# A change to a kernel

A Trainium2 kernel in Tile for eight cores. Each change is traced through the code before it is run; then its result is given, and at the end why.

## The inputs

From the reference program:

~~~python
kernel_name = 'mk_flamingo_gated_d1_seqx_r4_aeed24'
~~~

The reference program's inputs, by name, type and shape, before any split over the cores:

~~~text
x: bfloat16 [16, 256, 256]
ctx_1024: bfloat16 [16, 256, 256]
g_xattn: bfloat16 [1]
g_ffn: bfloat16 [1]
L0_xattn_w_q: bfloat16 [256, 256]
L0_xattn_b_q: bfloat16 [256]
L0_xattn_w_k: bfloat16 [256, 256]
L0_xattn_b_k: bfloat16 [256]
L0_xattn_w_v: bfloat16 [256, 256]
L0_xattn_b_v: bfloat16 [256]
L0_xattn_w_o: bfloat16 [256, 256]
L0_xattn_b_o: bfloat16 [256]
L0_ffn_conf_w: bfloat16 [8, 256]
L0_ffn_conf_b: bfloat16 [8]
L0_ffn_gate_w: bfloat16 [8, 1024, 256]
L0_ffn_up_w: bfloat16 [8, 1024, 256]
L0_ffn_down_w: bfloat16 [8, 256, 1024]
L0_ffn_wealth: bfloat16 [8]
~~~

## The kernel

This version passes the check below.

~~~python
import concourse.bass as bass
import concourse.tile as tile
from concourse import dve_ops, mybir
BF = mybir.dt.bfloat16
F32 = mybir.dt.float32
F16 = mybir.dt.float16
ENGS = [mybir.EngineType.PE, mybir.EngineType.Activation, mybir.EngineType.DVE]
I32 = mybir.dt.int32
U32 = mybir.dt.uint32
ALU = mybir.AluOpType
ACTF = mybir.ActivationFunctionType
AX = mybir.AxisListType
PSUM = bass.MemoryType.PSUM
GROUPS = [list(range(8))]
ALL8 = ("core_a", "core_b", "hbm")
def input_shard_spec():
    return {
        "x": (ALL8, None, None),
        "ctx_1024": (ALL8, None, None),
        "L0_ffn_gate_w": (None, ALL8, None),
        "L0_ffn_up_w": (None, ALL8, None),
        "L0_ffn_down_w": (None, None, ALL8),
    }
def kernel(tc, ins, outs):
    nc = tc.nc
    from contextlib import ExitStack
    with ExitStack() as es:
        sb = es.enter_context(tc.tile_pool(name="sb", bufs=1))
        wk = es.enter_context(tc.tile_pool(name="wk", bufs=2))
        es1 = es.enter_context(ExitStack())
        p1 = es1.enter_context(tc.tile_pool(name="p1", bufs=1))
        def row(ap):
            return ap.rearrange("(o n) -> o n", o=1)
        x_sb = sb.tile([128, 4, 256], BF, name="x_sb")
        ctx_sb = p1.tile([128, 4, 256], BF, name="ctx_sb")
        nc.sync.dma_start(out=x_sb[:], in_=ins["x"][:].rearrange("b (t p) d -> p (b t) d", p=128))
        nc.scalar.dma_start(out=ctx_sb[:], in_=ins["ctx_1024"][:].rearrange("b (t p) d -> p (b t) d", p=128))
        wnat = {}
        for i, n in enumerate(("q", "k", "v", "o")):
            wnat[n] = p1.tile([128, 2, 256], BF, name=f"wnat_{n}")
            eng = nc.sync if i % 2 == 0 else nc.scalar
            eng.dma_start(out=wnat[n][:], in_=ins[f"L0_xattn_w_{n}"][:].rearrange("(o p) d -> p o d", p=128))
        brow = {}
        for n in ("q", "k"):
            brow[n] = sb.tile([1, 16, 32], BF, name=f"brow_{n}")
            nc.vector.memset(brow[n][:], 0.0)
            if n == "k":
                nc.vector.memset(brow[n][:, :, 16:17], 1.0)
            nc.sync.dma_start(out=brow[n][:, :, 0:16], in_=row(ins[f"L0_xattn_b_{n}"][:]).rearrange("o (h d) -> o h d", d=16))
        for n in ("v", "o"):
            brow[n] = sb.tile([1, 256], BF, name=f"brow_{n}")
            nc.sync.dma_start(out=brow[n][:], in_=row(ins[f"L0_xattn_b_{n}"][:]))
        gate_sb = p1.tile([128, 8, 256], BF, name="gate_sb")
        up_sb = p1.tile([128, 8, 256], BF, name="up_sb")
        down_sb = p1.tile([128, 8, 2, 128], BF, name="down_sb")
        nc.sync.dma_start(out=gate_sb[:], in_=ins["L0_ffn_gate_w"][:].rearrange("e p d -> p e d"))
        nc.scalar.dma_start(out=up_sb[:], in_=ins["L0_ffn_up_w"][:].rearrange("e p d -> p e d"))
        nc.sync.dma_start(out=down_sb[:], in_=ins["L0_ffn_down_w"][:].rearrange("e (o p) i -> p e o i", p=128))
        misc = sb.tile([1, 32], BF, name="misc")
        nc.sync.dma_start(out=misc[:, 0:1], in_=row(ins["g_xattn"][:]))
        nc.sync.dma_start(out=misc[:, 1:2], in_=row(ins["g_ffn"][:]))
        nc.sync.dma_start(out=misc[:, 8:16], in_=row(ins["L0_ffn_conf_b"][:]))
        nc.sync.dma_start(out=misc[:, 16:24], in_=row(ins["L0_ffn_wealth"][:]))
        conf_sb = sb.tile([8, 256], BF, name="conf_sb")
        nc.sync.dma_start(out=conf_sb[:], in_=ins["L0_ffn_conf_w"][:])
        identf = sb.tile([128, 128], F32, name="identf")
        ident = sb.tile([128, 128], BF, name="ident")
        nc.gpsimd.memset(identf[:], 0.0)
        nc.gpsimd.affine_select(out=identf[:], in_=identf[:], compare_op=ALU.not_equal, fill=1.0, base=0, pattern=[[-1, 128]], channel_multiplier=1)
        nc.vector.tensor_copy(out=ident[:], in_=identf[:])
        ones = sb.tile([1, 256], BF, name="ones")
        nc.vector.memset(ones[:], 1.0)
        onesf = sb.tile([1, 128], F32, name="onesf")
        nc.vector.memset(onesf[:], 1.0)
        miscf = sb.tile([1, 32], F32, name="miscf")
        nc.vector.tensor_copy(out=miscf[:, 0:2], in_=misc[:, 0:2])
        nc.vector.tensor_copy(out=miscf[:, 8:24], in_=misc[:, 8:24])
        zeros = sb.tile([1, 512], BF, name="zeros")
        nc.gpsimd.memset(zeros[:], 0.0)
        mhalf = sb.tile([128, 1], F32, name="mhalf")
        nc.vector.memset(mhalf[:], -0.5)
        iota8 = sb.tile([128, 4, 2, 8], F32, name="iota8")
        nc.gpsimd.iota(iota8[:], pattern=[[0, 4], [0, 2], [1, 8]], base=0, channel_multiplier=0, allow_small_or_imprecise_dtypes=True)
        slots = sb.tile([128, 1024], F16, name="slots")
        nc.gpsimd.iota(slots[:], pattern=[[1, 1024]], base=1, channel_multiplier=0, allow_small_or_imprecise_dtypes=True)
        onesb = sb.tile([128, 128], BF, name="onesb")
        nc.gpsimd.memset(onesb[:], 1.0)
        tri = sb.tile([128, 128], BF, name="tri")
        nc.gpsimd.affine_select(out=tri[:], in_=onesb[:], compare_op=ALU.is_gt, fill=0.0, base=0, pattern=[[1, 128]], channel_multiplier=-1)
        all_w = [sb.tile([128, 8, 1536], BF, name=f"all_w{k}") for k in range(4)]
        with tc.tile_pool(name="ps1", bufs=1, space=PSUM) as ps:
            def pE():
                return ps.tile([128, 1024], F32, name="pE", tag="E", bufs=2)
            def pM(shape=(128, 512), dt=F32):
                return ps.tile(list(shape), dt, name="pM", tag="M", bufs=2)
            def pA(shape, dt=F32):
                return ps.tile(list(shape), dt, name="pA", tag="A", bufs=1)
            def pT(shape, dt=BF):
                return ps.tile(list(shape), dt, name="pT", tag="T", bufs=1)
            wT = {}
            for n in ("q", "k", "v", "o"):
                pt = pM((128, 2, 256), BF)
                for ib in range(2):
                    for ob in range(2):
                        nc.tensor.transpose(pt[:, ib, ob * 128:(ob + 1) * 128], wnat[n][:, ob, ib * 128:(ib + 1) * 128], ident[:])
                if n in ("q", "k"):
                    wT[n] = sb.tile([128, 2, 16, 32], BF, name=f"wT_{n}")
                    nc.gpsimd.memset(wT[n][:], 0.0)
                    nc.vector.tensor_copy(out=wT[n][:, :, :, 0:16], in_=pt[:].rearrange("p i (h d) -> p i h d", d=16))
                else:
                    wT[n] = sb.tile([128, 2, 256], BF, name=f"wT_{n}")
                    nc.vector.tensor_copy(out=wT[n][:], in_=pt[:])
            gps = pT((128, 2), F32)
            nc.tensor.matmul(gps[:], lhsT=onesf[:], rhs=miscf[:, 0:2], start=True, stop=True)
            tg = sb.tile([128, 2], F32, name="tg")
            nc.scalar.activation(out=tg[:], in_=gps[:], func=ACTF.Tanh)
            def layernorm(src_tile, t, dst):
                st = wk.tile([128, 6], F32, name="ln_st", tag="ln_st")
                mv = wk.tile([128, 2], F32, name="ln_mv", tag="ln_mv")
                rs = wk.tile([128, 1], F32, name="ln_rs", tag="ln_rs")
                nc.vector.bn_stats(out=st[:], in_=src_tile[:, t, :])
                nc.vector.bn_aggr(out=mv[:], in_=st[:])
                nc.vector.tensor_scalar(rs[:], mv[:, 1:2], 1e-5, None, ALU.add)
                nc.gpsimd.tensor_tensor(out=rs[:], in0=rs[:], in1=mhalf[:], op=ALU.pow)
                nc.vector.tensor_scalar(dst, src_tile[:, t, :], mv[:, 0:1], rs[:], ALU.subtract, ALU.mult)
            xn = sb.tile([128, 4, 256], BF, name="xn")
            xnT, ctxT, qp, kp, va = [], [], [], [], []
            for b in range(2):
                pt = pM((128, 2, 256), BF)
                for qt in range(2):
                    layernorm(x_sb, 2 * b + qt, xn[:, 2 * b + qt, :])
                    for ib in range(2):
                        nc.tensor.transpose(pt[:, ib, qt * 128:(qt + 1) * 128], xn[:, 2 * b + qt, ib * 128:(ib + 1) * 128], ident[:])
                xt = p1.tile([128, 2, 256], BF, name=f"xnT{b}")
                nc.scalar.copy(out=xt[:], in_=pt[:])
                pt = pM((128, 2, 256), BF)
                for qt in range(2):
                    for ib in range(2):
                        nc.tensor.transpose(pt[:, ib, qt * 128:(qt + 1) * 128], ctx_sb[:, 2 * b + qt, ib * 128:(ib + 1) * 128], ident[:])
                ct = p1.tile([128, 2, 256], BF, name=f"ctxT{b}")
                nc.vector.tensor_copy(out=ct[:], in_=pt[:])
                def proj(n, src):
                    pe = pE()
                    for g in range(4):
                        o = pe[:, g * 256:(g + 1) * 256]
                        for ib in range(2):
                            nc.tensor.matmul(o, lhsT=wT[n][:, ib, g * 4:(g + 1) * 4, :].rearrange("p h d -> p (h d)"), rhs=src[:, ib, :], start=(ib == 0), stop=False)
                        nc.tensor.matmul(o, lhsT=brow[n][:, g * 4:(g + 1) * 4, :].rearrange("p h d -> p (h d)"), rhs=ones[:], start=False, stop=True)
                    return pe
                pe = proj("q", xt)
                q = p1.tile([128, 4, 256], BF, name=f"qp{b}")
                nc.scalar.activation(out=q[:].rearrange("p g n -> p (g n)"), in_=pe[:], func=ACTF.Copy, scale=0.25)
                pe = proj("k", ct)
                k = p1.tile([128, 4, 256], BF, name=f"kp{b}")
                nc.vector.tensor_copy(out=k[:].rearrange("p g n -> p (g n)"), in_=pe[:])
                v = p1.tile([128, 2, 16, 17], BF, name=f"va{b}")
                nc.gpsimd.memset(v[:, :, :, 16:17], 1.0)
                pv = pM((128, 2, 256))
                for kt in range(2):
                    for ib in range(2):
                        nc.tensor.matmul(pv[:, kt, :], lhsT=ct[:, ib, kt * 128:(kt + 1) * 128], rhs=wT["v"][:, ib, :], start=(ib == 0), stop=False)
                    nc.tensor.matmul(pv[:, kt, :], lhsT=ones[:, 0:128], rhs=brow["v"][:], start=False, stop=True)
                nc.scalar.copy(out=v[:, :, :, 0:16], in_=pv[:].rearrange("p t (h d) -> p t h d", d=16))
                xnT.append(xt); ctxT.append(ct); qp.append(q); kp.append(k); va.append(v)
            my_w = [p1.tile([128, 1536], BF, name=f"my_w{k}") for k in range(4)]
            for e in range(8):
                pt = pM((128, 768), BF)
                for ib in range(2):
                    nc.tensor.transpose(pt[:, ib * 128:(ib + 1) * 128], gate_sb[:, e, ib * 128:(ib + 1) * 128], ident[:])
                    nc.tensor.transpose(pt[:, 256 + ib * 128:256 + (ib + 1) * 128], up_sb[:, e, ib * 128:(ib + 1) * 128], ident[:])
                    nc.tensor.transpose(pt[:, 512 + ib * 128:512 + (ib + 1) * 128], down_sb[:, e, ib, :], ident[:])
                nc.vector.tensor_copy(out=my_w[e // 2][:, (e % 2) * 768:(e % 2 + 1) * 768], in_=pt[:])
            with tc.collective(replica_groups=GROUPS, shared_outs=[w[:] for w in all_w], sems=4) as cc:
                for k in range(4):
                    inc = cc.remote_dma_broadcast_einops(all_w[k][:], my_w[k][:], remote_sem=cc.sems[k], repeat="R p f -> S p R f")
                    cc.wait_inc(cc.sems[k], inc, acquire=[all_w[k][:]])
            x1 = sb.tile([128, 4, 256], F32, name="x1")
            for b in range(2):
                mpad = p1.tile([128, 2, 16, 32], BF, name=f"mpad{b}")
                nc.gpsimd.memset(mpad[:], 0.0)
                att = p1.tile([128, 2, 256], BF, name=f"att{b}")
                for g in range(4):
                    for j in range(4):
                        h = g * 4 + j
                        pm = pM((128, 2, 256))
                        r = slice(32 * j, 32 * j + 32)
                        for qt in range(2):
                            nc.tensor.matmul(pm[:, qt, :], lhsT=qp[b][r, g, qt * 128:(qt + 1) * 128], rhs=kp[b][r, g, :], start=True, stop=True)
                        nc.vector.tensor_reduce(out=mpad[:, :, h, 16:17].rearrange("p t o -> p (t o)"), in_=pm[:], axis=AX.X, op=ALU.max, negate=True)
                    mt = pT((128, 256))
                    for qt in range(2):
                        nc.tensor.transpose(mt[:, qt * 128:(qt + 1) * 128], mpad[:, qt, g * 4:(g + 1) * 4, :].rearrange("p h d -> p (h d)"), ident[:])
                    qa = wk.tile([128, 256], BF, name="qa", tag="qa")
                    nc.vector.tensor_tensor(out=qa[:], in0=mt[:], in1=qp[b][:, g, :], op=ALU.add)
                    pa = pA((128, 2, 4, 17))
                    for jp in range(2):
                        pe = pE()
                        pev = pe[:].rearrange("p (j k q) -> p j k q", j=2, k=2)
                        for jj in range(2):
                            r = slice(32 * (2 * jp + jj), 32 * (2 * jp + jj) + 32)
                            for kb in range(2):
                                nc.tensor.matmul(pev[:, jj, kb, :], lhsT=kp[b][r, g, kb * 128:(kb + 1) * 128], rhs=qa[r, :], start=True, stop=True)
                        pt_ = wk.tile([128, 2, 2, 256], BF, name="pexp", tag="pexp", bufs=3)
                        nc.scalar.activation(out=pt_[:].rearrange("p j k q -> p (j k q)"), in_=pe[:], func=ACTF.Exp)
                        for jj in range(2):
                            j = 2 * jp + jj
                            for qt in range(2):
                                for kb in range(2):
                                    nc.tensor.matmul(pa[:, qt, j, :], lhsT=pt_[:, jj, kb, qt * 128:(qt + 1) * 128], rhs=va[b][:, kb, g * 4 + j, :], start=(kb == 0), stop=(kb == 1))
                    rc = wk.tile([128, 2, 4, 1], F32, name="rc", tag="rc")
                    nc.vector.reciprocal(out=rc[:], in_=pa[:, :, :, 16:17])
                    for qt in range(2):
                        nc.vector.tensor_tensor(
                            out=att[:, qt, g * 64:(g + 1) * 64].rearrange("p (h d) -> p h d", d=16),
                            in0=pa[:, qt, :, 0:16], in1=rc[:, qt].to_broadcast([128, 4, 16]), op=ALU.mult)
                pt = pM((128, 2, 256), BF)
                for qt in range(2):
                    for ib in range(2):
                        nc.tensor.transpose(pt[:, ib, qt * 128:(qt + 1) * 128], att[:, qt, ib * 128:(ib + 1) * 128], ident[:])
                aT = wk.tile([128, 2, 256], BF, name="aT", tag="aT")
                nc.scalar.copy(out=aT[:], in_=pt[:])
                po = pM((128, 2, 256))
                for qt in range(2):
                    for ib in range(2):
                        nc.tensor.matmul(po[:, qt, :], lhsT=aT[:, ib, qt * 128:(qt + 1) * 128], rhs=wT["o"][:, ib, :], start=(ib == 0), stop=False)
                    nc.tensor.matmul(po[:, qt, :], lhsT=ones[:, 0:128], rhs=brow["o"][:], start=False, stop=True)
                nc.vector.scalar_tensor_tensor(out=x1[:, 2 * b:2 * b + 2, :], in0=po[:], scalar=tg[:, 0:1], in1=x_sb[:, 2 * b:2 * b + 2, :], op0=ALU.mult, op1=ALU.add)
            xf = p1.tile([128, 4, 256], F32, name="xf")
            xb = sb.tile([128, 4, 256], BF, name="xb")
            xTf = p1.tile([128, 2, 512], F32, name="xTf")
            for t in range(4):
                layernorm(x1, t, xf[:, t, :])
                nc.scalar.copy(out=xb[:, t, :], in_=xf[:, t, :])
                pt = pM((128, 2, 128))
                for ib in range(2):
                    nc.tensor.transpose(pt[:, ib, :], xf[:, t, ib * 128:(ib + 1) * 128], identf[:])
                nc.vector.tensor_copy(out=xTf[:, :, t * 128:(t + 1) * 128], in_=pt[:])
            conf_f = sb.tile([8, 256], F32, name="conf_f")
            nc.vector.tensor_copy(out=conf_f[:], in_=conf_sb[:])
            pc = pT((128, 2, 8), F32)
            for ib in range(2):
                nc.tensor.transpose(pc[:, ib, :], conf_f[:, ib * 128:(ib + 1) * 128], identf[0:8, 0:8])
            confT = sb.tile([128, 2, 8], F32, name="confT")
            nc.vector.tensor_copy(out=confT[:], in_=pc[:])
            pw = pT((128, 8), F32)
            nc.tensor.matmul(pw[:], lhsT=onesf[:], rhs=miscf[:, 16:24], start=True, stop=True)
            wealth = sb.tile([128, 8], F32, name="wealth")
            nc.vector.tensor_copy(out=wealth[:], in_=pw[:])
            pl = pA((128, 4, 8))
            for t in range(4):
                for ib in range(2):
                    nc.tensor.matmul(pl[:, t, :], lhsT=xTf[:, ib, t * 128:(t + 1) * 128], rhs=confT[:, ib, :], start=(ib == 0), stop=False)
                nc.tensor.matmul(pl[:, t, :], lhsT=onesf[:], rhs=miscf[:, 8:16], start=False, stop=True)
            bids = sb.tile([128, 4, 8], F32, name="bids")
            nc.scalar.activation(out=bids[:], in_=pl[:], func=ACTF.Tanh, scale=0.5)
            nc.vector.tensor_scalar(bids[:], bids[:], 0.5, 0.5, ALU.mult, ALU.add)
            nc.vector.tensor_tensor(out=bids[:], in0=bids[:], in1=wealth[:].rearrange("p (o e) -> p o e", o=1).to_broadcast([128, 4, 8]), op=ALU.mult)
            top = sb.tile([128, 4, 8], F32, name="top")
            idx = sb.tile([128, 4, 8], U32, name="idx")
            for t in range(4):
                nc.vector.max(out=top[:, t, :], in_=bids[:, t, :])
                nc.vector.max_index(out=idx[:, t, :], in_max=top[:, t, :], in_values=bids[:, t, :])
            dw = sb.tile([128, 4, 1], F32, name="dw")
            w12 = sb.tile([128, 4, 2], F32, name="w12")
            nc.vector.tensor_tensor(out=dw[:], in0=top[:, :, 1:2], in1=top[:, :, 0:1], op=ALU.subtract)
            nc.scalar.activation(out=dw[:], in_=dw[:], func=ACTF.Exp)
            idxf = sb.tile([128, 4, 2, 1], F32, name="idxf")
            nc.vector.tensor_copy(out=idxf[:], in_=idx[:, :, 0:2].rearrange("p t (k o) -> p t k o", o=1))
            oh = sb.tile([128, 4, 2, 8], BF, name="oh")
            nc.vector.tensor_tensor(out=oh[:], in0=iota8[:], in1=idxf[:].to_broadcast([128, 4, 2, 8]), op=ALU.is_equal)
            sel = sb.tile([128, 4, 8], BF, name="sel")
            nc.vector.tensor_tensor(out=sel[:], in0=oh[:, :, 0, :], in1=oh[:, :, 1, :], op=ALU.add)
            before = sb.tile([128, 4, 8], BF, name="before")
            pre = sb.tile([128, 4, 16], BF, name="pre")
            to = sb.tile([128, 2, 8], BF, name="to")
            nc.gpsimd.memset(before[:, 0, :], 0.0)
            nc.gpsimd.memset(pre[:], 0.0)
            for t in range(3):
                nc.vector.tensor_tensor(out=before[:, t + 1, :], in0=before[:, t, :], in1=sel[:, t, :], op=ALU.add)
            nc.vector.tensor_tensor(out=to[:, 0, :], in0=before[:, 3, :], in1=sel[:, 3, :], op=ALU.add)
            nc.vector.tensor_tensor(out=pre[:, 0, 8:16], in0=before[:, 3, :], in1=sel[:, 3, :], op=ALU.add)
            nc.vector.tensor_tensor(out=pre[:, 1, 8:16], in0=pre[:, 0, 7:15], in1=pre[:, 0, 6:14], op=ALU.add)
            nc.vector.tensor_tensor(out=pre[:, 2, 8:16], in0=pre[:, 1, 8:16], in1=pre[:, 1, 6:14], op=ALU.add)
            nc.vector.tensor_tensor(out=to[:, 1, :], in0=pre[:, 2, 8:16], in1=pre[:, 2, 4:12], op=ALU.add)
            pns = pT((128, 16), F32)
            nc.tensor.matmul(pns[:], lhsT=onesb[:], rhs=to[:].rearrange("p a e -> p (a e)"), start=True, stop=True)
            prk = pA((128, 4, 8))
            nc.tensor.matmul(prk[:].rearrange("p t e -> p (t e)"), lhsT=tri[:], rhs=sel[:].rearrange("p t e -> p (t e)"), start=True, stop=False)
            nc.tensor.matmul(prk[:].rearrange("p t e -> p (t e)"), lhsT=onesb[:], rhs=before[:].rearrange("p t e -> p (t e)"), start=False, stop=True)
            ns = sb.tile([128, 16], I32, name="ns")
            nc.vector.tensor_scalar(ns[:, 0:8], pns[:, 0:8], 1.0, None, ALU.max)
            nc.vector.tensor_copy(out=ns[:, 8:16], in_=pns[:, 8:16])
            rk = sb.tile([128, 4, 8], F32, name="rk")
            nc.vector.scalar_tensor_tensor(out=rk[:], in0=prk[:], scalar=1.0, in1=sel[:], op0=ALU.add, op1=ALU.mult)
            base = sb.tile([128, 1, 8], F32, name="base")
            nc.vector.tensor_copy(out=base[:, 0, :], in_=pns[:, 8:16])
            place = sb.tile([128, 4, 1, 8], F32, name="place")
            nc.vector.tensor_tensor(out=place[:, :, 0, :], in0=rk[:], in1=base[:].to_broadcast([128, 4, 8]), op=ALU.add)
            prod = sb.tile([128, 4, 2, 8], F32, name="prod")
            pos = sb.tile([128, 4, 2], F32, name="pos")
            nc.vector.tensor_tensor(out=prod[:], in0=oh[:], in1=place[:].to_broadcast([128, 4, 2, 8]), op=ALU.mult)
            nc.vector.tensor_reduce(out=pos[:], in_=prod[:], axis=AX.X, op=ALU.add)
            nc.vector.tensor_scalar(w12[:, :, 0:1], dw[:], 1.0, None, ALU.add)
            nc.vector.reciprocal(out=w12[:, :, 0:1], in_=w12[:, :, 0:1])
            nc.vector.tensor_tensor(out=w12[:, :, 1:2], in0=dw[:], in1=w12[:, :, 0:1], op=ALU.mult)
            nc.vector.tensor_scalar(w12[:], w12[:], tg[:, 1:2], None, ALU.mult)
        es1.close()
        p2 = es.enter_context(tc.tile_pool(name="p2", bufs=1, reuse_waits="tile"))
        w2 = es.enter_context(tc.tile_pool(name="w2", bufs=2, reuse_waits="tile"))
        order = es.enter_context(tc.manual_schedule(engines=set(ENGS)))
        why = "counts of 512 tokens, clamped to 1 or more, and their prefix sums"
        def load(i, lim, engines):
            return list(nc.values_load_multi_w_load_instructions(ns[0:1, 4 * i:4 * i + 4], engines=engines, min_val=lim[0], max_val=lim[1], skip_runtime_bounds_check_because=why)[1])
        num = load(0, (1, 512), ENGS) + load(1, (1, 512), ENGS)
        regs = {}
        for eng in (nc.vector, nc.tensor, nc.scalar):
            regs[eng] = [eng.shape_register(e) for e in range(8)]
            for e in range(0, 8, 4):
                eng.move_shape(regs[eng][e:e + 4], [[(1, num[e + i])] for i in range(4)])
        with tc.tile_pool(name="ps2", bufs=1, space=PSUM, reuse_waits="tile") as ps:
            ya = p2.tile([128, 1536], BF, name="ya")
            yb = p2.tile([128, 1536], BF, name="yb")
            picks, xgs = {}, {}
            yps = ps.tile([128, 2, 512], F32, name="yps", tag="y", bufs=1)
            for ob in range(2):
                nc.tensor.matmul(yps[:, ob, :], lhsT=zeros[:, 0:128], rhs=zeros[:], start=True, stop=True)
            def shaped(ap, eng, e):
                return ap.shape_from_register(regs[eng][e])
            def mark(e):
                picks[e] = w2.tile([128, 4, 512], BF, name="picks", tag="picks")
                for t in range(4):
                    nc.vector.tensor_scalar(shaped(picks[e][:, t, :], nc.vector, e), shaped(slots[:, 0:512], nc.vector, e), rk[:, t, e:e + 1], None, ALU.is_equal)
            def gather(e):
                px = [ps.tile([128, 512], F32, name="px", tag=tg_, bufs=3) for tg_ in "gu"]
                for t in range(4):
                    for ib in range(2):
                        nc.tensor.matmul(shaped(px[ib][:], nc.tensor, e), lhsT=xb[:, t, ib * 128:(ib + 1) * 128], rhs=shaped(picks[e][:, t, :], nc.tensor, e), start=(t == 0), stop=(t == 3))
                xgs[e] = w2.tile([128, 2, 512], BF, name="xg", tag="xg")
                nc.scalar.activation(out=shaped(xgs[e][:, 0, :], nc.scalar, e), in_=shaped(px[0][:], nc.scalar, e), func=ACTF.Copy)
                nc.vector.tensor_copy(out=shaped(xgs[e][:, 1, :], nc.vector, e), in_=shaped(px[1][:], nc.vector, e))
            wsel = p2.tile([128, 4, 1024], BF, name="wsel")
            wselT = p2.tile([128, 8, 512], BF, name="wselT")
            def weigh(t):
                half = w2.tile([128, 2, 1024], BF, name="half", tag="half", bufs=2)
                for k in range(2):
                    nc.gpsimd.tensor_scalar(half[:, k, :], slots[:], pos[:, t, k:k + 1], w12[:, t, k:k + 1], ALU.is_equal, ALU.mult)
                nc.gpsimd.tensor_tensor(out=wsel[:, t, :], in0=half[:, 0, :], in1=half[:, 1, :], op=ALU.add)
            def turn(c):
                pt = ps.tile([128, 512], BF, name="pwT", tag="g", bufs=3)
                for t in range(4):
                    nc.tensor.transpose(pt[:, t * 128:(t + 1) * 128], wsel[:, t, c * 128:(c + 1) * 128], ident[:])
                nc.scalar.copy(out=wselT[:, c, :], in_=pt[:])
            mark(0)
            off = load(2, (0, 1024), ENGS[1:]) + load(3, (0, 1024), ENGS[1:])
            gather(0)
            for t in range(4):
                weigh(t)
            pend = []
            def down(e, r, h):
                k, eo = e // 2, (e % 2) * 768
                for ob in range(2):
                    nc.tensor.matmul(shaped(yps[:, ob, :], nc.tensor, e), lhsT=all_w[k][:, r, eo + 512 + ob * 128:eo + 512 + (ob + 1) * 128], rhs=shaped(h[:], nc.tensor, e), start=(r == 0), stop=(r == 7))
                if r == 7:
                    nc.scalar.copy(out=ya[:, bass.ds(off[e], 512)], in_=yps[:, 0, :])
                    nc.vector.tensor_copy(out=yb[:, bass.ds(off[e], 512)], in_=yps[:, 1, :])
            for e in range(8):
                k, eo = e // 2, (e % 2) * 768
                for r in range(8):
                    pg = ps.tile([128, 512], F32, name="pg", tag="g", bufs=3)
                    pu = ps.tile([128, 512], F32, name="pu", tag="u", bufs=3)
                    for ib in range(2):
                        nc.tensor.matmul(shaped(pg[:], nc.tensor, e), lhsT=all_w[k][:, r, eo + ib * 128:eo + (ib + 1) * 128], rhs=shaped(xgs[e][:, ib, :], nc.tensor, e), start=(ib == 0), stop=(ib == 1))
                    for ib in range(2):
                        nc.tensor.matmul(shaped(pu[:], nc.tensor, e), lhsT=all_w[k][:, r, eo + 256 + ib * 128:eo + 256 + (ib + 1) * 128], rhs=shaped(xgs[e][:, ib, :], nc.tensor, e), start=(ib == 0), stop=(ib == 1))
                    sg = w2.tile([128, 512], BF, name="sg", tag="sg", bufs=4)
                    nc.scalar.activation(out=shaped(sg[:], nc.scalar, e), in_=shaped(pg[:], nc.scalar, e), func=ACTF.Silu)
                    h = w2.tile([128, 512], BF, name="h", tag="h", bufs=6)
                    nc.vector.custom_op(dve_ops.TENSOR_MUL_SAT, out=shaped(h[:], nc.vector, e), in0=shaped(pu[:], nc.vector, e), in1=shaped(sg[:], nc.vector, e), s0=3e38, s1=-3e38)
                    pend.append((e, r, h))
                    keep = {2: 3, 3: 4, 4: 3}.get(r, 2)
                    while len(pend) > keep:
                        down(*pend.pop(0))
                    if r == 2 and e < 7:
                        mark(e + 1)
                    if r == 5 and e < 7:
                        gather(e + 1)
                    if e == 7:
                        turn(r)
            while pend:
                down(*pend.pop(0))
            yn = p2.tile([128, 8, 2, 128], BF, name="yn")
            for c in range(8):
                pt = ps.tile([128, 2, 128], BF, name="pyn", tag="gu"[c % 2], bufs=3)
                for ob, y in enumerate((ya, yb)):
                    nc.tensor.transpose(pt[:, ob, :], y[:, c * 128:(c + 1) * 128], ident[:])
                if c % 2:
                    nc.scalar.copy(out=yn[:, c], in_=pt[:])
                else:
                    nc.vector.tensor_copy(out=yn[:, c], in_=pt[:])
            res = p2.tile([128, 4, 256], BF, name="res")
            for t in range(4):
                po = ps.tile([128, 256], F32, name="po", tag="gu"[t % 2], bufs=3)
                for c in range(8):
                    nc.tensor.matmul(po[:], lhsT=wselT[:, c, t * 128:(t + 1) * 128], rhs=yn[:, c].rearrange("p o d -> p (o d)"), start=(c == 0), stop=(c == 7))
                nc.vector.tensor_tensor(out=res[:, t, :], in0=po[:], in1=x1[:, t, :], op=ALU.add)
            every = p2.tile([128, 8, 1024], BF, name="every")
            with tc.collective(replica_groups=GROUPS, shared_outs=[every[:]], sems=1) as cc:
                inc = cc.remote_dma_broadcast_einops(every[:], res[:].rearrange("p t d -> p (t d)"), remote_sem=cc.sems[0], repeat="R p f -> S p R f")
                cc.wait_inc(cc.sems[0], inc, acquire=[every[:]])
            ov = outs[0][:].rearrange("(r b) (t p) d -> p r (b t) d", r=8, p=128)
            for r in range(8):
                eng = nc.sync if r % 2 == 0 else nc.scalar
                eng.dma_start(out=ov[:, r], in_=every[:, r, :].rearrange("p (t d) -> p t d", d=256))
~~~

## The check

Each version is built for the chip and then run in the instruction-level simulator with its race detector on. The run must end, and the outputs must be finite and agree with the reference within bounds. A version can fail by a data race, a semaphore race, a deadlock, NaN or inf, wrong values, a read of memory that it has not written, or a refusal by the build. The simulator fills memory that was never written with NaN and refuses most reads of bytes that still belong to an earlier tile. Tile gives a tile its slot at its first write; tiles of one tag take their slots in the order in which the code first writes them, while other ready work may be reordered; a deadlock over slots is found when the kernel is built.

## Change 1, to the kernel above

~~~diff
--- before.py
+++ after.py
@@ -282,6 +282,8 @@
             nc.vector.tensor_tensor(out=pre[:, 1, 8:16], in0=pre[:, 0, 7:15], in1=pre[:, 0, 6:14], op=ALU.add)
             nc.vector.tensor_tensor(out=pre[:, 2, 8:16], in0=pre[:, 1, 8:16], in1=pre[:, 1, 6:14], op=ALU.add)
             nc.vector.tensor_tensor(out=to[:, 1, :], in0=pre[:, 2, 8:16], in1=pre[:, 2, 4:12], op=ALU.add)
+            warm = sb.tile([128, 1], F32, name="warm")
+            nc.scalar.activation(out=warm[:], in_=dw[:, 0, :], func=ACTF.Silu)
             pns = pT((128, 16), F32)
             nc.tensor.matmul(pns[:], lhsT=onesb[:], rhs=to[:].rearrange("p a e -> p (a e)"), start=True, stop=True)
             prk = pA((128, 4, 8))
@@ -340,29 +342,39 @@
                 nc.vector.tensor_copy(out=shaped(xgs[e][:, 1, :], nc.vector, e), in_=shaped(px[1][:], nc.vector, e))
             wsel = p2.tile([128, 4, 1024], BF, name="wsel")
             wselT = p2.tile([128, 8, 512], BF, name="wselT")
-            def weigh(t):
-                half = w2.tile([128, 2, 1024], BF, name="half", tag="half", bufs=2)
-                for k in range(2):
-                    nc.gpsimd.tensor_scalar(half[:, k, :], slots[:], pos[:, t, k:k + 1], w12[:, t, k:k + 1], ALU.is_equal, ALU.mult)
-                nc.gpsimd.tensor_tensor(out=wsel[:, t, :], in0=half[:, 0, :], in1=half[:, 1, :], op=ALU.add)
+            halves = {}
+            def weigh(t, i):
+                if i == 0:
+                    halves[t] = w2.tile([128, 2, 1024], BF, name="half", tag="half", bufs=1)
+                half = halves[t]
+                if i < 2:
+                    nc.vector.tensor_scalar(half[:, i, :], slots[:], pos[:, t, i:i + 1], w12[:, t, i:i + 1], ALU.is_equal, ALU.mult)
+                else:
+                    nc.vector.tensor_tensor(out=wsel[:, t, :], in0=half[:, 0, :], in1=half[:, 1, :], op=ALU.add)
             def turn(c):
                 pt = ps.tile([128, 512], BF, name="pwT", tag="g", bufs=3)
                 for t in range(4):
                     nc.tensor.transpose(pt[:, t * 128:(t + 1) * 128], wsel[:, t, c * 128:(c + 1) * 128], ident[:])
-                nc.scalar.copy(out=wselT[:, c, :], in_=pt[:])
+                if c % 2:
+                    nc.scalar.copy(out=wselT[:, c, :], in_=pt[:])
+                else:
+                    nc.vector.tensor_copy(out=wselT[:, c, :], in_=pt[:])
             mark(0)
-            off = load(2, (0, 1024), ENGS[1:]) + load(3, (0, 1024), ENGS[1:])
+            off = load(2, (0, 1024), [mybir.EngineType.Pool]) + load(3, (0, 1024), [mybir.EngineType.Pool])
             gather(0)
-            for t in range(4):
-                weigh(t)
             pend = []
             def down(e, r, h):
                 k, eo = e // 2, (e % 2) * 768
                 for ob in range(2):
                     nc.tensor.matmul(shaped(yps[:, ob, :], nc.tensor, e), lhsT=all_w[k][:, r, eo + 512 + ob * 128:eo + 512 + (ob + 1) * 128], rhs=shaped(h[:], nc.tensor, e), start=(r == 0), stop=(r == 7))
                 if r == 7:
-                    nc.scalar.copy(out=ya[:, bass.ds(off[e], 512)], in_=yps[:, 0, :])
-                    nc.vector.tensor_copy(out=yb[:, bass.ds(off[e], 512)], in_=yps[:, 1, :])
+                    ye = w2.tile([128, 2, 512], BF, name="ye", tag="ye")
+                    if e < 2:
+                        nc.gpsimd.memset(ye[:], 0.0)
+                    nc.scalar.activation(out=shaped(ye[:, 0, :], nc.scalar, e), in_=shaped(yps[:, 0, :], nc.scalar, e), func=ACTF.Copy)
+                    nc.vector.tensor_copy(out=shaped(ye[:, 1, :], nc.vector, e), in_=shaped(yps[:, 1, :], nc.vector, e))
+                    nc.gpsimd.tensor_copy(out=ya[:, bass.ds(off[e], 512)], in_=ye[:, 0, :])
+                    nc.gpsimd.tensor_copy(out=yb[:, bass.ds(off[e], 512)], in_=ye[:, 1, :])
             for e in range(8):
                 k, eo = e // 2, (e % 2) * 768
                 for r in range(8):
@@ -384,8 +396,10 @@
                         mark(e + 1)
                     if r == 5 and e < 7:
                         gather(e + 1)
-                    if e == 7:
-                        turn(r)
+                    if e < 4 and r in (3, 5, 7):
+                        weigh(e, (r - 3) // 2)
+                    if e >= 4 and r in (3, 7):
+                        turn(2 * (e - 4) + r // 4)
             while pend:
                 down(*pend.pop(0))
             yn = p2.tile([128, 8, 2, 128], BF, name="yn")
~~~

### Trace

1. The hunks, in order.
 - `warm` is a new `sb` tile [128,1] F32, and a Silu reads `dw[:, 0, :]`.
 - `weigh(t, i)` moves from gpsimd to vector and is split into three parts. Tag `half` goes from 2 buffers to 1.
 - `turn` evacuates on scalar for odd c and on vector for even c.
 - `off` is loaded on Pool only, and the four early `weigh` calls go.
 - `down` at r == 7 goes through a new tag `ye` in `w2` (bufs 2, [128,2,512] BF). A gpsimd memset runs for e < 2, shaped copies fill `ye`, and full-width gpsimd copies go to `ya` and `yb`.
 - `weigh` runs at e < 4, r in (3,5,7). `turn` runs at e >= 4, r in (3,7).

2. `warm`. `dw` is [128,4,1], so `dw[:, 0, :]` is [128,1], the same shape as `warm`. Its last write before this point is the Exp activation into `dw[:]`. Nobody reads `warm`. Silu is already used in the kernel, and the build places table loads, so only time changes. This place is clean.

3. `weigh` on vector. Is each operand legal? `slots` is F16 in SBUF, with integers 1 to 1024, all exact in F16. The scalars `pos[:, t, i:i+1]` and `w12[:, t, i:i+1]` are both F32, and the Trainium skill's page on DVE scalar operands wants one dtype for two pointer scalars, which holds. All operands start at partition 0, so the two-input add over `half` has no quadrant mismatch. The operands are legal.

4. Indices of `weigh`. r=3 gives i=0, r=5 gives 1, r=7 gives 2. e=0 does t=0, e=1 does t=1, e=3 does t=3. Part 0 writes `half[:, 0, :]`, part 1 `half[:, 1, :]`, and part 2 reads both and writes `wsel[:, t, :]`. So `wsel` is complete after e=3, r=7.

5. Can `half` with one buffer deadlock? Tile t's last access is part 2 at (e=t, r=7). Tile t+1's first write is at (e=t+1, r=3), later in code and on the same engine, DVE. The slot is free by then, so no cycle forms.

6. `turn` indices. e=4: r=3 gives c = 0 + 0 = 0, and r=7 gives c = 1. e=5 gives 2 and 3, and e=7 gives 6 and 7. All eight chunks are covered, each once. The first reads all four t of `wsel[:, t, 0:128]`, complete by step 4. The final matmuls read `wselT[:, c, ...]` after the loop. Every chunk is written.

7. `turn` and tag `g`. `pwT` takes one of 3 slots among `pg` and `px`. At e=4, r=3 the `pg` before it has its only reader, Silu, already issued in code order. At e=4, r=7 the same holds. Each `pwT` is read by one copy that directly follows its transposes. Every slot wait therefore looks backwards in program order, so there is no cycle. The vector copy reads PSUM BF16, which VectorE may read at any dtype, and writes SBUF. The bank holds one tile, so PE and DVE are separated by the tile dependency.

8. `off` on Pool. `off[e]` is used only in the two gpsimd copies, and the final code reads `ya` and `yb` with static slices. No use on ACT or DVE remains. The bound 1024 + 512 = 1536 equals the width of `ya`. `ns` is written by DVE before it, a tracked tile. Both values and range hold.

9. gpsimd operands. `ye`, `ya` and `yb` are SBUF, so the no-PSUM rule is kept, and PSUM is read by scalar and vector only. `yps[:, 0, :]` and `yps[:, 1, :]` are each 512 F32, or 2 KiB, so ACT and DVE touch different banks. No bank collision arises.

10. Overlap in `ya`. Expert e writes 512 columns from off[e], and expert e+1 begins at off[e] + count[e] and overwrites the tail. Both are Pool instructions on the same partitions, each Q7 core serving its own 16 partitions in order, and both write one tile with dynamic ranges. Code order is kept by WAW tracking. The ranges cover all 1024 picks, so columns 0 to 1023 end up valid.

11. `ye` for the first trips. e=0: memset of all 2 x 512 columns by gpsimd, then ACT writes `ye[:, 0, 0:num[0]]` and DVE writes `ye[:, 1, 0:num[0]]`. gpsimd then reads `ye[:, 0, :]` and `ye[:, 1, :]` in full. Columns num[0] to 511 are zeros of this tile, so the read is covered. e=1 is the same in slot 1.

12. e=2. `ye = w2.tile(...)` is a new tile in the slot of e=0's tile, since bufs is 2. `if e < 2:` is false, so nothing clears it. The writes are `shaped(ye[:, 0, :], nc.scalar, e)` and its vector twin, which write num[2] columns at run time. The read is `in_=ye[:, 0, :]`, 512 columns, unshaped. Suppose num[2] is 128: columns 128 to 511, 768 bytes per half per partition, were last written as part of the e=0 tile. Do they hold anything of the new tile? No line writes them after the slot passes on.

13. Could the counts hide this? It needs num[e] = 512 for every e from 2 to 7. The counts sum to 1024 over eight experts (two picks by 512 tokens), so at most two can be 512. Some expert of 2 to 7 is certain to leave a tail.

14. Would the arithmetic mind? The tail is finite data or zeros of e=0, copied to `ya` beyond the valid range, then overwritten by the next expert or left at columns of 1024 and above. The values would be right. But the check refuses a copy's read of bytes that still belong to an earlier tile, whatever becomes of them. The passing code reads `yps` full width too, but `yps` is one tile, filled once by the zeros matmul, so it never changes owner. Nothing closes the suspicion for `ye`.

15. Space. `half` gives back 4096 B and `ye` takes 2 x 2048 = 4096 B, so `w2` is unchanged. `warm` adds at most a small padded row. Space is not a concern.

16. Weighing. Scheduling, indices, engines, registers and `ya` order all hold. The one fault is the full-width gpsimd read of `ye` from e=2 on, which depends on the persistence of an earlier tile's bytes in the slot. It occurs on every schedule, given counts below 512. The forecast is a refused read of another tile's bytes at expert 2. The remaining doubt is whether the ownership check follows run-time shaped writes this finely.

Verdict before the run: it reads memory that it has not written, or goes out of bounds (chance of passing: 24 in 100).

### Result

The version read memory that it had not written, or went out of bounds.

~~~text
concourse.bass_interp.WorkerFailure: Worker process crashed during simulation: 1 (exit code 1), 2 (exit code 1), 3 (exit code 1), 4 (exit code 1), 5 (exit code 1), 6 (exit code 1), 7 (exit code 1), 8 (exit code 1)
Worker 1 raised RuntimeError: Attempt to read data for sbuf tensor ye_1533 (id: 212) accessed memory that's potentially conflicting with
- ye_1285 (line 371, id: 172)
(The other workers' errors are in this exception's `raised`, and on stderr.)
~~~

## Trying a fix

Steps 12 to 14 found this. Likely ye_1533 (id 212) is the tile of e = 2, and ye_1285 (id 172, line 371) the tile of e = 0 in its slot. Each new `ye` needs its tail written, so the memset must run for every e; `if e < 2:` is the faulty line.

~~~diff
--- before.py
+++ after.py
@@ -370,6 +370,5 @@
                 if r == 7:
                     ye = w2.tile([128, 2, 512], BF, name="ye", tag="ye")
-                    if e < 2:
-                        nc.gpsimd.memset(ye[:], 0.0)
+                    nc.gpsimd.memset(ye[:], 0.0)
                     nc.scalar.activation(out=shaped(ye[:, 0, :], nc.scalar, e), in_=shaped(yps[:, 0, :], nc.scalar, e), func=ACTF.Copy)
                     nc.vector.tensor_copy(out=shaped(ye[:, 1, :], nc.vector, e), in_=shaped(yps[:, 1, :], nc.vector, e))
~~~

The memset now writes all 2 x 512 columns of each tile before the shaped copies, so both full-width reads stay inside it. Six more Pool memsets each wait for the copies two experts back, which lie earlier in the code, so no cycle forms. Space is unchanged. The other `w2` tiles are read in the shape in which they were written, or in full after full writes. A fault hidden in `turn` or the later `ya` writes is the remaining doubt. Chance of passing: 90 in 100.

The patched version passed the check.

The run confirms that a tile cleared for each expert ends the refusal and that no second fault shows in the check; the patched version was not run on a chip. The patch cures the fault and gives up clearing only the first two tiles. "the memset must run for every e" is too strong: a full-width read needs owned, written tails, which two long-lived tiles, cleared once like `yps`, could also supply.

## Why change 1 failed

The deciding rule is the check's: no copy may read bytes that still belong to an earlier tile. Before the change `yps` met it as one tile, filled by the zeros matmul. By the code only the checker objects (not run on a chip): the tails are finite, each lies inside the 512 columns that the next expert rewrites from off[e+1], and the last lies at column 1024 or above, which `y[:, c * 128:(c + 1) * 128]` never reads.

The trace in hindsight. The forecast was right. Steps 12 and 13 decided it, and both hold. The recounts hold too: 384 columns of 2 bytes are 768 bytes, and `half` gives back 4096 B against 4096 B for `ye`. The result settles the doubt in step 16 about whether the ownership check follows run-time shaped writes: it does. "At expert 2" there stays likely, since it needs num[2] below 512 and the message names no expert. Step 14's claim that the values would be right follows from the code; the pass of the patched version does not test it, because its tails are zeros.

To carry over. When a run-time shaped write fills a tile from a rotating tag and a later read takes its full width, check that every new tile has its tail written, and not only the first `bufs` ones. A single long-lived tile cleared once satisfies this check, but stale tails must then be shown to be overwritten or unread.
